# A change to a kernel

A Trainium2 kernel in Tile. Each change is traced through the code before it is run; then its result is given, and at the end why.

## The inputs

From the reference program:

~~~python
kernel_name = 'mk_conv_attn_hybrid_d4_conv_nhwc96_4543e3'
~~~

The reference program's inputs, by name, type and shape:

~~~text
x: float32 [4, 64, 64, 96]
L0_conv_in_proj_w: float32 [384, 96]
L0_conv_conv_w: float32 [192, 1, 3, 3]
L0_conv_conv_b: float32 [192]
L0_conv_x_proj_w: float32 [4, 38, 192]
L0_conv_dt_w: float32 [4, 192, 6]
L0_conv_dt_b: float32 [4, 192]
L0_conv_A_logs: float32 [768, 16]
L0_conv_Ds: float32 [768]
L0_conv_ln_w: float32 [192]
L0_conv_ln_b: float32 [192]
L0_conv_out_proj_w: float32 [96, 192]
L1_conv_in_proj_w: float32 [384, 96]
L1_conv_conv_w: float32 [192, 1, 3, 3]
L1_conv_conv_b: float32 [192]
L1_conv_x_proj_weight: float32 [4, 38, 192]
L1_conv_dt_projs_weight: float32 [4, 192, 6]
L1_conv_dt_projs_bias: float32 [4, 192]
L1_conv_A_logs: float32 [768, 16]
L1_conv_Ds: float32 [768]
L1_conv_ln_gamma: float32 [192]
L1_conv_ln_beta: float32 [192]
L1_conv_out_proj_w: float32 [96, 192]
L2_attn_Wqkv: float32 [96, 288]
L2_attn_bqkv: float32 [288]
L2_attn_Wff: float32 [96, 96]
L2_attn_bff: float32 [96]
L2_ffn_W1: float32 [384, 96]
L2_ffn_b1: float32 [384]
L2_ffn_W2: float32 [96, 384]
L2_ffn_b2: float32 [96]
L3_attn_Wqkv: float32 [96, 288]
L3_attn_bqkv: float32 [288]
L3_attn_Wff: float32 [96, 96]
L3_attn_bff: float32 [96]
L3_ffn_W1: float32 [384, 96]
L3_ffn_b1: float32 [384]
L3_ffn_W2: float32 [96, 384]
L3_ffn_b2: float32 [96]
~~~

## The kernel

This version passes the check below. Parts that the changes do not touch are left out, as marked.

~~~python
from contextlib import ExitStack
import concourse.bass as bass
import concourse.tile as tile
from concourse import mybir
from concourse.masks import make_identity
from concourse._compat import with_exitstack
F32 = mybir.dt.float32
F16 = mybir.dt.float16
BF16 = mybir.dt.bfloat16
F8 = mybir.dt.float8e5
AF = mybir.ActivationFunctionType
ALU = mybir.AluOpType
C = 96
D = 192
N = 16
R = 6
K = 4
HW = 64
L = HW * HW
T = 512
NT = L // T
TB = 1024
NTB = L // TB
J = 3
NG = 2
GN = N // NG
MANUAL = {mybir.EngineType.PE, mybir.EngineType.DVE, mybir.EngineType.Activation, mybir.EngineType.Pool}
POOL_N = (1, 4, 7, 10, 13)
@with_exitstack
def kernel_body(ctx: ExitStack, tc: tile.TileContext, ins, out, layers=(0, 1, 2, 3)):
# ... lines 31 to 37 stand in the diff
    def st(shape, dtype, tag, bufs, name=None):
        return sp.tile(shape, dtype, tag=tag, name=name or tag, bufs=bufs)
    def psB():
        return ps.tile([128, TB], F32, tag="psB", name="psB", bufs=2)
    def psY():
        return ps.tile([128, TB], F32, tag="psY", name="psY", bufs=1)
    def psM(shape):
        return ps.tile(shape, F32, tag="psM", name="psM", bufs=2)
    def rep(shape, name):
# ... lines 47 to 54 stand in the diff
        return st(shape, F32, "thin", 3, name)
    def small(shape, name, dtype=F32):
        return st(shape, dtype, name, 2, name)
    ident = wp.tile([128, 128], F32, tag="ident", name="ident")
    make_identity(nc, ident)
    mhalf = wp.tile([128, 32], F32, tag="mhalf", name="mhalf")
    nc.vector.memset(mhalf, -0.5)
    gmat = wp.tile([C, C], F32, tag="gmat", name="gmat")
    nc.sync.dma_start(gmat, ins["c_gmat"])
    hmask = wp.tile([C, C], F32, tag="hmask", name="hmask")
    nc.sync.dma_start(hmask, ins["c_hmask"])
    m32 = thin([128, 32], "m32")
    nc.vector.tensor_add(m32, ident[:, 0:32], ident[:, 32:64])
    nc.vector.tensor_add(m32, m32, ident[:, 64:96])
# ... lines 69 to 78 stand in the diff
            nc.sync.dma_start(t[64 * i : 64 * i + 64], src.rearrange("(j c) k -> c j k", c=64))
# ... lines 80 to 91 stand in the diff
    W = {li: scan_weights(li) for li in layers if li < 2}
    def conv_weights(li):
        p = f"L{li}_"
        w = {"cb": per_channel("cb", 1, ins[p + "cb"], p + "cb")}
        wf = w["wf"] = st([C, 9, D], F32, "wf", 1)
        nc.sync.dma_start(wf, ins[p + "cw"].partition_broadcast(C))
        wx = thin([C, D], "wx")
        nc.sync.dma_start(wx, ins[p + "win"][:, 0:D])
        nc.vector.tensor_mul(wf, wf, wx.unsqueeze(1).broadcast_to([C, 9, D]))
        wz = w["wz"] = st([C, D], F32, "wz", 1)
        nc.sync.dma_start(wz, ins[p + "win"][:, D:])
        return w
# ... lines 104 to 121 stand in the diff
        ff = st([C + 1, n, C], F32, "w1", 1, "ff")
# ... lines 123 to 129 stand in the diff
            nc.vector.tensor_copy(q, t, saturate=False)
        qkv = st([C + 1, n, 3 * C], F32, "wf", 1, "qkv")
        for a, li in enumerate(at):
            p = f"L{li}_"
            for t, name in ((qkv, "qkv"), (ff, "ff")):
                nc.sync.dma_start(t[0:C, a], ins[p + "w" + name])
                nc.sync.dma_start(t[C : C + 1, a], ins[p + "b" + name])
            quantized(w1[:, a], ins[p + "w1"], [C, 4 * C])
            quantized(w2[:, a], ins[p + "w2"].rearrange("(m p) c -> p m c", p=128), [128, 3, C])
            b1 = small([128, 3], "b1q", F8)
            quantized(b1, ins[p + "b1"], [128, 3])
            nc.vector.tensor_copy(b1f[:, a], b1)
            b2 = small([128, C], "b2q", F8)
            quantized(b2, ins[p + "b2"].partition_broadcast(128), [128, C])
            nc.vector.tensor_copy(b2f[:, a], b2)
        return {li: {"qkv": qkv[:, a], "ff": ff[:, a], "w1": w1[:, a], "w2": w2[:, a], "b1f": b1f[:, a], "b2f": b2f[:, a]}
                for a, li in enumerate(at)}
    def rsqrt(var, n, m, eps):
        t = small([n, m], f"rs{m}")
        nc.vector.tensor_scalar_add(t, var, eps)
        r = small([n, m], f"rstd{m}")
        nc.gpsimd.tensor_tensor(r, t, mhalf[0:n, 0:m], ALU.pow)
        return r
    eps = wp.tile([128, 1], F32, tag="eps", name="eps")
    nc.vector.memset(eps, 1e-5)
    def conv_pieces(w, xin, xc, zg, done):
        norms = []
        for i in range(2):
            stats = small([C, NT, 6], "gst")
            for t in range(NT):
                xb = thin([C, T], "xb")
                nc.sync.dma_start(xb, xin[i][:, t * T : (t + 1) * T])
                if t:
                    yield False
                nc.vector.bn_stats(stats[:, t, :], xb)
            mv = small([C, 2], "gmv")
            nc.vector.bn_aggr(mv, stats)
            yield False
            pm = psM([C, 1])
            nc.tensor.matmul(pm, gmat, mv[:, 0:1], start=True, stop=True)
            yield True
            mean = small([C, 1], "gmean")
            nc.vector.tensor_copy(mean, pm)
            dev = small([C, 1], "gdev")
            nc.vector.tensor_sub(dev, mv[:, 0:1], mean)
            nc.vector.tensor_mul(dev, dev, dev)
            nc.vector.tensor_add(dev, dev, mv[:, 1:2])
            yield False
            pv = psM([C, 1])
            nc.tensor.matmul(pv, gmat, dev, start=True, stop=True)
            yield True
            t = small([C, 1], "grs")
            nc.vector.tensor_scalar_add(t, pv, 1e-5)
            scale = small([C, 1], f"gscale{i}")
            nc.gpsimd.tensor_tensor(scale, t, mhalf[0:C, 0:1], ALU.pow)
            yield False
            shift = small([C, 1], f"gshift{i}")
            nc.vector.scalar_tensor_tensor(shift, mean, -1.0, scale, ALU.mult, ALU.mult)
            norms.append((scale, shift))
        rows = T // HW
        def load(t):
            pads = []
            for i in range(2):
                r0, r1 = t * rows - 1, (t + 1) * rows + 1
                lo, hi = max(r0, 0), min(r1, HW)
                pad = wide([C, rows + 2, HW + 2], "pad")
                nc.vector.memset(pad[:, :, 0:1], 0.0)
                nc.vector.memset(pad[:, :, HW + 1 : HW + 2], 0.0)
                if lo > r0:
                    nc.vector.memset(pad[:, 0, 1 : HW + 1], 0.0)
                if hi < r1:
                    nc.vector.memset(pad[:, rows + 1, 1 : HW + 1], 0.0)
                inner = pad[:, lo - r0 : hi - r0, 1 : HW + 1]
                nc.sync.dma_start(inner, xin[i][:, lo * HW : hi * HW].rearrange("p (r c) -> p r c", c=HW))
                pads.append((pad, inner))
            return pads
        coming = load(0)
        for t in range(NT):
            pads, coming = coming, None
            yield False
            for i in range(2):
                nc.scalar.activation(pads[i][1], pads[i][1], AF.Identity, bias=norms[i][1], scale=norms[i][0])
            yield False
            for j in range(J):
                px = psM([128, T])
                for tap in range(9):
                    for i in range(2):
                        nc.tensor.matmul(
                            px[64 * i : 64 * i + 64], w["wf"][:, tap, 64 * j : 64 * j + 64],
                            pads[i][0][:, tap // 3 : tap // 3 + rows, tap % 3 : tap % 3 + HW],
                            start=(tap == 0), stop=(tap == 8),
                        )
                    yield True
                xo = thin([128, T], "xo")
                nc.scalar.activation(xo, px, AF.Silu, bias=w["cb"][:, j, :])
                pz = psM([128, T])
                for i in range(2):
                    nc.tensor.matmul(
                        pz[64 * i : 64 * i + 64], w["wz"][:, 64 * j : 64 * j + 64],
                        pads[i][0][:, 1 : 1 + rows, 1 : 1 + HW], start=True, stop=True,
                    )
                zo = thin([128, T], "zo")
# ... lines 232 to 234 left out
                if j == J - 1 and t + 1 < NT:
                    coming = load(t + 1)
                if j == J - 1:
                    done[0] += 1
                yield False
    def tail_pieces(w, y, xc, zg, xin, xout, wide=wide, thin=thin, psM=psM):
        U = 256
        for t in range(L // U):
            tt = slice(t * U, (t + 1) * U)
            yu, xu, yt, zu = (wide([128, J, U], n) for n in ("yu", "xu", "yt", "zu"))
            yt = yt.rearrange("p j (q c) -> p (j q c)", q=2).rearrange("p (q i j c) -> p q i j c", q=2, i=2, j=J)
            yn = yu.rearrange("p j c -> p (j c)").rearrange("p (q j i c) -> p q j i c", q=2, j=J, i=2)
            nc.sync.dma_start(yu, y[:, :, tt])
            nc.sync.dma_start(xu, xc[:, :, tt])
            nc.sync.dma_start(zu, zg[:, :, tt])
            yield False
            yield False
            stats = small([128, 2, 2, 6], "yst")
            def statistics(q):
                for i in range(2):
                    nc.vector.bn_stats(stats[:, q, i, :], yt[:, q, i].rearrange("p j c -> p (j c)"))
            for q in range(2):
                tok = slice(q * 128, (q + 1) * 128)
                pt = psM([128, 2, D])
                for j in range(J):
                    o = pt[:, :, 64 * j : 64 * j + 64]
                    nc.tensor.matmul(o, yu[:, j, tok], ident, start=True, stop=False)
                    nc.tensor.matmul(o, xu[:, j, tok], w["dg"][:, j, :], start=False, stop=True)
                yield True
                nc.scalar.copy(yt[:, q], pt.rearrange("p i (j c) -> p i j c", j=J))
                if q:
                    statistics(0)
            yield False
            statistics(1)
            mv = small([128, 4, 2], "ymv")
            for q in range(2):
                for i in range(2):
                    nc.vector.bn_aggr(mv[:, 2 * q + i, :], stats[:, q, i, :])
            yield False
            var = small([128, 4], "yvar")
            nc.scalar.activation(var, mv[:, :, 1], AF.Identity, bias=eps)
            nb = small([128, 4], "ynb")
            nc.scalar.activation(nb, mv[:, :, 0], AF.Copy, scale=-1.0)
            rstd = small([128, 4], "yrstd")
            nc.gpsimd.tensor_tensor(rstd, var, mhalf[:, 0:4], ALU.pow)
            nc.gpsimd.tensor_mul(nb, nb, rstd)
            yield False
            yield False
            def normalize(q):
                for i in range(2):
                    c = 2 * q + i
                    nc.scalar.activation(
                        yn[:, q, :, i, :], yt[:, q, i], AF.Identity, bias=nb[:, c : c + 1], scale=rstd[:, c : c + 1]
                    )
            normalize(0)
            for q in range(2):
                tok = slice(q * 128, (q + 1) * 128)
                at = slice(t * U + q * 128, t * U + (q + 1) * 128)
                xr = thin([C, 2, 128], "xr")
                for i in range(2):
                    nc.sync.dma_start(xr[:, i, :], xin[i][:, at])
                yield False
                pn = psM([128, J, 128])
# ... lines 298 to 303 stand in the diff
                    normalize(1)
                yield True
                xo = thin([C, 2, 128], "xn")
                for i in range(2):
                    half = slice(64 * i, 64 * i + 64)
# ... lines 309 to 316 stand in the diff
            yield False
    def pieces(li, k, t):
        if li == 0:
# ... lines 320 to 336 stand in the diff
            return (
                lambda v: v.rearrange("p (a i b j) -> p i a b j", i=s, j=s, b=HW // s)[:, r],
                lambda o: o.rearrange("p (a b i j) -> p i a b j", i=s, j=s, b=HW // s)[:, r],
            )
        def by_band(a):
            return (
# ... lines 343 to 357 stand in the diff
                nc.sync.dma_start(xp, ins[f"L{li}_xp"][k])
                dtw = st([76, J, 128], F32, "dtw", 1)
                nc.sync.dma_start(dtw[64:76], ins[f"L{li}_dtw"][k])
# ... lines 361 to 376 stand in the diff
            if j == 0:
                pps.append(psM([76, T]))
            nc.tensor.matmul(
                pps[s], order[0][0][:, j, :], xs[j][:, halves[s]], start=(j == 0), stop=(j == J - 1)
# ... lines 381 to 449 stand in the diff
        for n in range(g * GN, (g + 1) * GN):
            for v in (0, 1):
                if v or n in POOL_N:
                    out += [(first + n - g * GN - (1 if v else 3), at, v, n, s) for s in range(2)]
        return sorted(out)
    def spread(task):
        _, at, v, n, s = task
        if s == 0:
            reps[at, v, n] = rep([128, TB], "crep" if v else "brep")
        ss = slice(s * T, (s + 1) * T)
        pc = psM([128, T])
        nc.tensor.matmul(pc, sel[:, n, :], made[at]["parts"][v][:, ss], start=True, stop=True)
        nc.scalar.copy(reps[at, v, n][:, ss], pc)
    def begin(i):
        at, g, j, n = tiles[i]
# ... lines 465 to 471 stand in the diff
    def row(i):
        at, g, j, n = tiles[i]
        if n not in POOL_N:
            for s in range(2):
                ss = slice(s * T, (s + 1) * T)
                nc.tensor.matmul(
                    scanned[i][0][:, ss], sel[:, n, :], made[at]["parts"][0][:, ss], start=True, stop=True
                )
    def decays(i, out):
# ... lines 481 to 492 stand in the diff
        c = j * N + n
        t = blocks[at][2]
        a, bu = (pb, f[:, 1:]) if n in POOL_N else (f[:, 1:], pb)
        nc.vector.tensor_tensor_scan(
            f[:, 1:], a, bu, 0.0 if t == 0 else states[at - 1][:, c : c + 1], ALU.mult, ALU.add
        )
        if t < NTB - 1:
            if at not in states:
                states[at] = st([128, J * N], F32, "state", 2)
            nc.scalar.copy(states[at][:, c : c + 1], f[:, TB : TB + 1])
    def weigh(i):
# ... lines 504 to 539 stand in the diff
        pn = psB()[0:C, 0:T]
        for q in range(4):
# ... lines 542 to 564 stand in the diff
        kvm = thin([C, C], "kvm")
# ... lines 566 to 572 stand in the diff
            nc.tensor.matmul(pv, kvm, qT, start=True, stop=True)
            yT = flow([C + 1, T], "yT")
            nc.gpsimd.memset(yT[C : C + 1, :], 1.0)
            nc.scalar.copy(yT[0:C, :], pv)
# ... lines 577 to 592 stand in the diff
                h16 = flow([128, T], "h16", F16)
                nc.scalar.copy(h16, ph)
                r16 = flow([128, T], "r16", F16)
                nc.vector.tensor_scalar(r16, h16, w["b1f"][:, m : m + 1], 0.0, ALU.add, ALU.max)
                nc.vector.tensor_copy(hq[:, m, :], r16, saturate=False)
            po = psY()[:, 0:T].rearrange("p (q c) -> p q c", c=128)
            for q in range(4):
                for m in range(3):
                    nc.tensor.matmul(
# ... lines 602 to 612 stand in the diff
    xcd, zgd, yd = (
        [dr.tile([128, J, L], F32, tag=f"{n}{ph}", name=f"{n}{ph}") for ph in range(len(phases))]
        for n in ("xcd", "zgd", "yd")
    )
    xd = {(li, b): dr.tile([C, L], F32, tag=f"xd{li}{b}", name=f"xd{li}{b}") for li in (0, 1) for b in range(NB)}
    xof = {b: ins["x"][b] for b in range(NB)}
    xins = []
    for li, pair in phases:
        two = (2 * pair, 2 * pair + 1)
        xins.append([xof[b] for b in two])
        xof.update({b: xd[li, b] for b in two})
    done = [[0] for _ in phases]
    cw, tw = {}, {}
    def conv(ph):
        li = phases[ph][0]
        if li not in cw:
            cw[li] = conv_weights(li)
        yield from conv_pieces(cw[li], xins[ph], xcd[ph], zgd[ph], done[ph])
    def tail(ph, **slots):
        li, pair = phases[ph]
        if li not in tw:
            tw[li] = tail_weights(li)
        yield from tail_pieces(
            tw[li], yd[ph], xcd[ph], zgd[ph], xins[ph], [xd[li, 2 * pair + i] for i in range(2)], **slots
        )
    def behind(ph):
        if ph == 0:
            yield from convs[0]
        if ph + 1 < len(phases) and ph == 0:
            yield from conv(1)
        if ph > 0:
            yield from tail(ph - 1)
            if ph + 1 < len(phases):
                yield from conv(ph + 1)
    blocks = [(ph, k, t) for ph in range(len(phases)) for k in range(K) for t in range(NTB)]
# ... lines 648 to 661 stand in the diff
        aside, holds = None, False
        def advance():
            nonlocal aside, holds
            holds = next(aside, None) if aside is not None else None
            if holds is None:
                aside = None
        rows, group = [], J * GN
        for i in range(-5, end + 4):
            if (i + 5) % group == 0 and i + 5 < end:
                rows += rows_of(*divmod((i + 5) // group, NG))
# ... lines 672 to 687 stand in the diff
                spread(ready.pop(0))
            if 0 <= i < end:
                scan(i)
            if 0 <= i + 2 < end and tiles[i + 2][3] in POOL_N:
                decays(i + 2, scanned[i + 2][0])
            for task in ready:
                spread(task)
            if 0 <= i + 1 < end:
                product(i + 1)
            if 0 <= i < end:
                weigh(i)
            at, place = divmod(i, per)
            if 0 <= i < end:
                if place == 4 and at % (K * NTB) == 0:
                    while aside is not None:
                        advance()
                    aside = behind(blocks[at][0])
# ... lines 705 to 737 stand in the diff
    for _ in tail(len(phases) - 1, wide=rep, thin=flow, psM=bank):
# ... lines 739 to 757 stand in the diff
    x = np.asarray(inputs["x"])
    a["x"] = x.transpose(0, 3, 1, 2).reshape(x.shape[0], C, L)
    names = {
        0: ("x_proj_w", "dt_w", "dt_b", "ln_w", "ln_b"),
        1: ("x_proj_weight", "dt_projs_weight", "dt_projs_bias", "ln_gamma", "ln_beta"),
    }
    for li, (xp, dtw, dtb, lnw, lnb) in names.items():
        g = {k: np.asarray(inputs[f"L{li}_conv_{k}"]) for k in
             ("in_proj_w", "conv_w", "conv_b", xp, dtw, dtb, "A_logs", "Ds", lnw, lnb, "out_proj_w")}
        p = f"L{li}_"
        a[p + "win"] = g["in_proj_w"].T
        a[p + "cw"] = g["conv_w"].reshape(D, 9).T
        a[p + "cb"] = g["conv_b"].reshape(D, 1)
        px, pd = g[xp].reshape(K, R + 2 * N, J, 64), g[dtw].reshape(K, J, 64, R)
        both = np.zeros((K, 128, J, 76), np.float32)
        back = np.zeros((K, 12, J, 128), np.float32)
        for i in range(2):
            half = slice(64 * i, 64 * i + 64)
            both[:, half, :, 16 * i : 16 * i + 16] = px[:, R : R + N].transpose(0, 3, 2, 1)
            both[:, half, :, 32 + 16 * i : 48 + 16 * i] = px[:, R + N :].transpose(0, 3, 2, 1)
            both[:, half, :, 64 + R * i : 64 + R * (i + 1)] = px[:, :R].transpose(0, 3, 2, 1)
            back[:, R * i : R * (i + 1), :, half] = pd.transpose(0, 3, 1, 2)
        a[p + "xp"], a[p + "dtw"] = both, back
        a[p + "dtb"] = g[dtb].T
        a[p + "alog"] = g["A_logs"].reshape(K, D, N)
        a[p + "ds"] = g["Ds"].reshape(K, D).T
        a[p + "lnw"] = g[lnw].reshape(D, 1)
        a[p + "lnb"] = g[lnb].reshape(D, 1)
        a[p + "ow"] = g["out_proj_w"].T
    for li in (2, 3):
        p, q = f"L{li}_", f"L{li}_attn_"
        a[p + "wqkv"] = np.asarray(inputs[q + "Wqkv"])
        a[p + "bqkv"] = np.asarray(inputs[q + "bqkv"]).reshape(1, 3 * C)
        a[p + "wff"] = np.asarray(inputs[q + "Wff"])
        a[p + "bff"] = np.asarray(inputs[q + "bff"]).reshape(1, C)
        q = f"L{li}_ffn_"
        a[p + "w1"] = np.asarray(inputs[q + "W1"]).T
        a[p + "b1"] = np.asarray(inputs[q + "b1"]).reshape(3, 128).T
        a[p + "w2"] = np.asarray(inputs[q + "W2"]).T
        a[p + "b2"] = np.asarray(inputs[q + "b2"])
    a["c_gmat"] = np.kron(np.eye(C // 3), np.full((3, 3), 1.0 / 3.0)).astype(np.float32)
    a["c_hmask"] = np.kron(np.eye(C // 16), np.full((16, 16), 0.25)).astype(np.float32)
    return {k: np.ascontiguousarray(v) for k, v in a.items()}
def build(a, layers=(0, 1, 2, 3)):
    import concourse.bacc as bacc
    import numpy as np
    nc = bacc.Bacc("TRN2", target_bir_lowering=False, num_devices=1)
    arrays = {f"in_{k}": v for k, v in a.items()}
    aps = {
        k: nc.dram_tensor(f"in_{k}", v.shape, mybir.dt.from_np(v.dtype), kind="ExternalInput").ap()
        for k, v in a.items()
    }
    out = nc.dram_tensor("out_0", (a["x"].shape[0], L, C), F32, kind="ExternalOutput").ap()
    with tile.TileContext(nc) as tc:
        kernel_body(tc, aps, out, layers=layers)
    return nc, arrays
def kernel(**inputs):
    from concourse.bass_utils import run_bass_kernel_spmd as run
    a = lay_out(inputs)
    nc, arrays = build(a)
    r = run(nc, [arrays], core_ids=[0])
    return r.results[0]["out_0"].reshape(a["x"].shape[0], HW, HW, C)
~~~

## The check

Each version is built for the chip and then run in the instruction-level simulator with its race detector on. The run must end, and the outputs must be finite and agree with the reference within bounds. A version can fail by a data race, a semaphore race, a deadlock, NaN or inf, wrong values, a read of memory that it has not written, or a refusal by the build. The simulator fills memory that was never written with NaN and refuses most reads of bytes that still belong to an earlier tile. Tile gives a tile its slot at its first write; tiles of one tag take their slots in the order in which the code first writes them, while other ready work may be reordered; a deadlock over slots is found when the kernel is built.

## Change 1, to the kernel above

~~~diff
--- before.py
+++ after.py
@@ -31,7 +31,6 @@
     nc = tc.nc
     NB = out.shape[0]
     wp = ctx.enter_context(tc.tile_pool(name="wp", bufs=1))
-    big = ctx.enter_context(tc.tile_pool(name="big", bufs=1))
     sp = ctx.enter_context(tc.tile_pool(name="sp", bufs=1))
     ps = ctx.enter_context(tc.tile_pool(name="ps", bufs=1, space=bass.MemoryType.PSUM))
     dr = ctx.enter_context(tc.tile_pool(name="dr", bufs=1, space=bass.MemoryType.DRAM))
@@ -47,8 +46,8 @@
         return st(shape, F32, "rep", 11, name)
     def flow(shape, name, dtype=F32):
         return st(shape, dtype, "flow", 6, name)
-    def raw(shape, name):
-        return st(shape, F32, "raw", 1, name)
+    def part(shape, name):
+        return st(shape, F32, "part", 4, name)
     def wide(shape, name):
         return st(shape, F32, "wide", 4, name)
     def thin(shape, name):
@@ -69,10 +68,13 @@
     nc.vector.tensor_add(m32, m32, ident[:, 96:128])
     sel = wp.tile([96, N, 128], BF16, tag="sel", name="sel")
     for i in range(2):
-        nc.vector.tensor_copy(
-            sel[:, :, 64 * i : 64 * i + 64],
-            m32[0:96, N * i : N * i + N].unsqueeze(2).broadcast_to([96, N, 64]),
-        )
+        for h in range(2):
+            nc.vector.tensor_copy(
+                sel[:, i::2, 64 * h : 64 * h + 64],
+                m32[0:96, N * i + h : N * i + N : 2].unsqueeze(2).broadcast_to([96, N // 2, 64]),
+            )
+    fold = wp.tile([128, 64], F32, tag="fold", name="fold")
+    nc.vector.tensor_add(fold, ident[:, 0:64], ident[:, 64:128])
     def per_channel(name, cols, src, tag):
         t = wp.tile([128, J, cols], F32, tag=tag, name=tag)
         for i in range(2):
@@ -80,12 +82,14 @@
         return t
     def scan_weights(li):
         p = f"L{li}_"
-        a = wp.tile([128, K, J, N], F32, tag=p + "a", name=p + "a")
-        for i in range(2):
+        a = wp.tile([128, K, J, N // 2], F32, tag=p + "a", name=p + "a")
+        for h in range(2):
             for k in range(K):
-                nc.sync.dma_start(
-                    a[64 * i : 64 * i + 64, k], ins[p + "alog"][k].rearrange("(j c) n -> c j n", c=64)
-                )
+                for j in range(J):
+                    nc.sync.dma_start(
+                        a[64 * h : 64 * h + 64, k, j],
+                        ins[p + "alog"][k].rearrange("(j c) (q h) -> h j c q", c=64, h=2)[h, j],
+                    )
         nc.scalar.activation(a, a, AF.Exp)
         nc.vector.tensor_scalar_mul(a, a, -1.0)
         return {"a": a, "dtb": per_channel("dtb", K, ins[p + "dtb"], p + "dtb")}
@@ -104,18 +108,15 @@
     def tail_weights(li):
         p = f"L{li}_"
         lnw, lnb, ds = (per_channel(n, m, ins[p + n], p + n) for n, m in (("lnw", 1), ("lnb", 1), ("ds", K)))
-        ow = thin([128, J, C], "ow")
-        w1, w2 = (st([128, J, C], F32, n, 1) for n in ("w1", "w2"))
+        ow = st([128, J, C], F32, "w1", 1, "ow")
         dsum = small([128, J, 1], "dsum")
         dg = st([128, J, 128], F32, "dg", 1)
         for i in range(2):
             nc.sync.dma_start(ow[64 * i : 64 * i + 64], ins[p + "ow"].rearrange("(j c) o -> c j o", c=64))
         nc.vector.reduce_sum(dsum, ds, axis=mybir.AxisListType.X)
         for j in range(J):
-            nc.vector.tensor_scalar_mul(w1[:, j, :], ow[:, j, :], lnw[:, j, :])
-            nc.vector.tensor_scalar_mul(w2[:, j, :], ow[:, j, :], lnb[:, j, :])
             nc.vector.tensor_scalar_mul(dg[:, j, :], ident, dsum[:, j, :])
-        return {"w1": w1, "w2": w2, "dg": dg}
+        return {"ow": ow, "lnw": lnw, "lnb": lnb, "dg": dg}
     def mlp_weights():
         at = [li for li in layers if li >= 2]
         n = len(at)
@@ -123,7 +124,7 @@
         w1 = st([C, n, 4 * C], F8, "wz", 1, "w1q")
         w2 = st([128, n, 3, C], F8, "dg", 1, "w2q")
         b1f = small([128, n, 3], "b1f")
-        b2f = st([128, n, C], F32, "w2", 1, "b2f")
+        b2f = st([128, n, C], F32, "dtw", 1, "b2f")
         def quantized(q, src, shape):
             t = wide(shape, "wq")
             nc.sync.dma_start(t, src)
@@ -298,6 +299,11 @@
                 for j in range(J):
                     nc.tensor.transpose(pn[:, j, :], yn[:, q, j].rearrange("p i c -> p (i c)"), ident)
                 yield True
+                for j in range(J):
+                    nc.scalar.activation(
+                        pn[:, j, :], pn[:, j, :], AF.Identity, bias=w["lnb"][:, j, :], scale=w["lnw"][:, j, :]
+                    )
+                yield True
                 gt = thin([128, J, 128], "gt")
                 nc.vector.tensor_mul(gt, pn, zu[:, :, tok])
                 if q == 0:
@@ -309,8 +315,7 @@
                     po = psM([C, 128])
                     nc.tensor.matmul(po, ident[0:C, 0:C], xr[:, i, :], start=True, stop=False)
                     for j in range(J):
-                        nc.tensor.matmul(po, w["w1"][half, j, :], gt[half, j, :], start=False, stop=False)
-                        nc.tensor.matmul(po, w["w2"][half, j, :], zu[half, j, tok], start=False, stop=(j == J - 1))
+                        nc.tensor.matmul(po, w["ow"][half, j, :], gt[half, j, :], start=False, stop=(j == J - 1))
                     yield True
                     nc.scalar.copy(xo[:, i, :], po)
                     nc.sync.dma_start(xout[i][:, at], xo[:, i, :])
@@ -320,17 +325,22 @@
             if k in (0, 2):
                 tt = t if k == 0 else NTB - 1 - t
                 img = lambda v: v[:, tt * TB : (tt + 1) * TB]
-                return img, [(lambda v: v if k == 0 else v[:, ::-1], lambda o: o)]
+                view = lambda v: v if k == 0 else v[:, ::-1]
+                return img, [(view, lambda o: o)], lambda py, v: [
+                    (py[:, s * T : (s + 1) * T], view(v)[:, s * T : (s + 1) * T]) for s in range(2)
+                ]
             cols = TB // HW
             tt = t if k == 1 else NTB - 1 - t
             img = lambda v: v.rearrange("p (h w) -> p h w", w=HW)[:, :, tt * cols : (tt + 1) * cols]
             def view(v):
                 v = v.rearrange("p h w -> p w h")
                 return v if k == 1 else v[:, ::-1, ::-1]
-            return img, [(view, lambda o: o.rearrange("p (w h) -> p w h", h=HW))]
+            return img, [(view, lambda o: o.rearrange("p (w h) -> p w h", h=HW))], lambda py, v: [
+                (py[:, s * T : (s + 1) * T], view(v)[:, s * cols // 2 : (s + 1) * cols // 2]) for s in range(2)
+            ]
         img = lambda v: v[:, t * TB : (t + 1) * TB]
         if k == 0:
-            return img, [(lambda v: v, lambda o: o)]
+            return img, [(lambda v: v, lambda o: o)], None
         s = 1 << k
         n = TB // (s * HW)
         def by_row(r):
@@ -343,15 +353,19 @@
                 lambda v: v.rearrange("p (a i b j) -> p a b i j", i=s, j=s, b=HW // s)[:, a],
                 lambda o: o.rearrange("p (a b i j) -> p a b i j", i=s, j=s, b=HW // s)[:, a],
             )
-        return img, [by_row(r) for r in range(s)] if s < n else [by_band(a) for a in range(n)]
+        def resumed(py, v):
+            v = v.rearrange("p (a i b j) -> p a b i j", i=s, j=s, b=HW // s)
+            return [(py[:, a * TB // n : (a + 1) * TB // n], v[:, a]) for a in range(n)]
+        return img, [by_row(r) for r in range(s)] if s < n else [by_band(a) for a in range(n)], resumed
+    def imaged(li, k, v):
+        return v.rearrange("p (h w) -> p h w", h=HW) if li == 0 and k in (1, 3) else v
     def prepare(ph, k, t):
         li = phases[ph][0]
-        img, views = pieces(li, k, t)
-        p = {"views": views, "img": img, "dus": [], "deltas": []}
-        xs, deltas = p["dus"], p["deltas"]
+        img, views, resumed = pieces(li, k, t)
+        p = {"views": views, "img": img, "resumed": resumed, "dus": [None] * J, "deltas": [None] * J}
+        xs, deltas = [], []
         halves = [slice(s * T, (s + 1) * T) for s in range(2)]
         raws, pps, cuts, rests, pds = [], [], [], [], []
-        held = {}
         def weights():
             if t == 0:
                 xp = st([128, J, 76], F32, "xp", 1)
@@ -361,16 +375,14 @@
                 order[0] = (xp, dtw)
         def load(j):
             if k == 0:
-                xs.append(st([128, TB], F32, "xs", 5))
+                xs.append(st([128, TB], F32, "xs", 3))
                 nc.sync.dma_start(xs[j], img(xcd[ph][:, j, :]))
                 return
-            r = raw([128, TB], "xraw")
-            if li == 0 and k in (1, 3):
-                r = r.rearrange("p (h w) -> p h w", h=HW)
+            r = imaged(li, k, st([128, TB], F32, "delta", 3, "xraw"))
             nc.sync.dma_start(r, img(xcd[ph][:, j, :]))
             raws.append(r)
         def permute(j):
-            xs.append(st([128, TB], F32, "xs", 5))
+            xs.append(st([128, TB], F32, "xs", 3))
             for src, dst in views:
                 nc.scalar.copy(dst(xs[j]), src(raws[j]))
         def project(s, j):
@@ -381,69 +393,72 @@
             )
         def cut0(s):
             if s == 0:
-                p["parts"] = [st([96, TB], BF16, "spB", 2), st([96, TB], BF16, "spC", 1)]
-                held["dts"] = raw([128, TB], "dts")
-                cuts.append(held["dts"][0:64].bitcast(BF16)[:, 0 : 3 * T].rearrange("p (q t) -> p q t", q=3))
-            else:
-                cuts.append(st([64, 3, T], BF16, "cut", 1))
-            nc.scalar.copy(held["dts"][64:76, halves[s]], pps[s][64:76])
+                p["parts"] = [st([96, TB], BF16, "spB", 2), st([96, TB], BF16, "spC", 2)]
+            cuts.append(st([64, 3, T], BF16, "cut", 1))
+            rests.append(thin([76, T], "rest"))
+            nc.scalar.copy(rests[s][64:76], pps[s][64:76])
             nc.scalar.copy(cuts[s][:, 0, :], pps[s][0:64])
         def cut1(s):
-            rests.append(thin([64, T], "rest"))
-            nc.vector.tensor_sub(rests[s], pps[s][0:64], cuts[s][:, 0, :])
+            nc.vector.tensor_sub(rests[s][0:64], pps[s][0:64], cuts[s][:, 0, :])
         def cut2(s):
-            nc.scalar.copy(cuts[s][:, 1, :], rests[s])
+            nc.scalar.copy(cuts[s][:, 1, :], rests[s][0:64])
         def cut3(s):
-            nc.gpsimd.tensor_sub(cuts[s][:, 2, :], rests[s], cuts[s][:, 1, :])
+            nc.gpsimd.tensor_sub(cuts[s][:, 2, :], rests[s][0:64], cuts[s][:, 1, :])
             for q in range(3):
                 for v in range(2):
                     nc.sync.dma_start(
                         p["parts"][v][32 * q : 32 * q + 32, halves[s]], cuts[s][32 * v : 32 * v + 32, q, :]
                     )
-        def steps(m):
+        def steps(s, j):
             pds.append(psM([128, T]))
             nc.tensor.matmul(
-                pds[m], order[0][1][64:76, m // 2, :], held["dts"][64:76, halves[m % 2]], start=True, stop=True
+                pds[-1], order[0][1][64:76, j, :], rests[s][64:76], start=True, stop=True
             )
-        def biased(m):
-            if m % 2 == 0:
-                deltas.append(st([128, TB], F32, "delta", 4))
+        def biased(s, j):
+            if s == 0:
+                deltas.append(st([128, TB], F32, "delta", 3))
             nc.scalar.activation(
-                deltas[m // 2][:, halves[m % 2]], pds[m], AF.Identity, bias=W[li]["dtb"][:, m // 2, k : k + 1]
+                deltas[j][:, halves[s]], pds[J * s + j], AF.Identity, bias=W[li]["dtb"][:, j, k : k + 1]
             )
         def softplus():
             for j in range(J):
                 nc.scalar.activation(deltas[j], deltas[j], AF.Softplus)
         def inputs(j):
             nc.gpsimd.tensor_mul(xs[j], deltas[j], xs[j])
+        def twice(j):
+            for key, of in (("deltas", deltas), ("dus", xs)):
+                p[key][j] = [st([128, TB], F32, "dup", 12, key[:-1]) for _ in range(2)]
+                for i in range(2):
+                    for h in range(2):
+                        nc.sync.dma_start(p[key][j][i][64 * h : 64 * h + 64], of[j][64 * i : 64 * i + 64])
         plan = {}
         def at(place, what, *arg):
             plan.setdefault(place, []).append((what, *arg))
-        at(28, weights)
+        base = 24 if k == 0 else 10
+        at(base - 4, weights)
         if k == 0:
             for j in range(J):
-                at(29 + j // 2, load, j)
+                at(base - 3 + j // 2, load, j)
         else:
-            at(10, load, 0)
-            at(14, permute, 0)
-            at(14, load, 1)
-            at(18, permute, 1)
-            at(18, load, 2)
-            at(31, permute, 2)
+            for j in range(J):
+                at(j * (j + 1) // 2, load, j)
+                at(6 + 2 * j, permute, j)
         for s in range(2):
             for j in range(J):
-                at(31 + s + j, project, s, j)
-            at(34 + s, cut0, s)
-            at(35 + s, cut1, s)
-            at(36 + s, cut2, s)
-            at(37 + s, cut3, s)
-        for m in range(2 * J):
-            at(36 + m, steps, m)
-            at(37 + m, biased, m)
-        at(42, softplus)
+                at(base + s + j, project, s, j)
+            at(base + 3 + s, cut0, s)
+            at(base + 4 + s, cut1, s)
+            at(base + 5 + s, cut2, s)
+            at(base + 6 + s, cut3, s)
+            for j in range(J):
+                at(base + 5 + J * s + j, steps, s, j)
+                at(base + 6 + J * s + j, biased, s, j)
+        at(base + 12, softplus)
         for j in range(J):
-            at(43 + j, inputs, j)
-        return p, plan
+            at(base + 13 + j, inputs, j)
+        for j, place in enumerate((32, 40, 47)):
+            at(max(place, base + 16 + j), twice, j)
+        return p, plan, range(base - 1, base + 13)
     def rows_of(at, g):
         first = (at * NG + g) * J * GN
         out = []
@@ -465,7 +480,7 @@
         f = flow([128, TB + 1], "f")
         pb = psB()
         if n in POOL_N:
-            nc.gpsimd.tensor_mul(f[:, 1:], made[at]["dus"][j], reps[at, 0, n])
+            nc.gpsimd.tensor_mul(f[:, 1:], made[at]["dus"][j][n % 2], reps[at, 0, n])
         else:
             decays(i, f[:, 1:])
         scanned[i] = (pb, f)
@@ -481,12 +496,12 @@
         at, g, j, n = tiles[i]
         ph, k, t = blocks[at]
         nc.scalar.activation(
-            out, made[at]["deltas"][j], AF.Exp, scale=W[phases[ph][0]]["a"][:, k, j, n : n + 1]
+            out, made[at]["deltas"][j][n % 2], AF.Exp, scale=W[phases[ph][0]]["a"][:, k, j, n // 2 : n // 2 + 1]
         )
     def product(i):
         at, g, j, n = tiles[i]
         if n not in POOL_N:
-            nc.vector.tensor_mul(scanned[i][0], scanned[i][0], made[at]["dus"][j])
+            nc.vector.tensor_mul(scanned[i][0], scanned[i][0], made[at]["dus"][j][n % 2])
     def scan(i):
         at, g, j, n = tiles[i]
         pb, f = scanned[i]
@@ -504,36 +519,54 @@
         at, g, j, n = tiles[i]
         f = scanned[i][1]
         nc.gpsimd.tensor_mul(f[:, 0:TB], f[:, 1:], reps[at, 1, n])
+    def recall(i):
+        at, g, j, n = tiles[i]
+        ph, k, t = blocks[at]
+        if k:
+            sums[at, j] = imaged(phases[ph][0], k, part([128, TB], "yold"))
+            nc.sync.dma_start(sums[at, j], made[at]["img"](yd[ph][:, j, :]))
+    def resume(i):
+        at, g, j, n = tiles[i]
+        py = sums[at, g, j] = psY()
+        if g == 0 and blocks[at][1] == 0:
+            return
+        old = sums.pop((at, j))
+        if g == 0:
+            parts = made[at]["resumed"](py, old)
+        else:
+            parts = [(py[:, s * T : (s + 1) * T], old[:, s * T : (s + 1) * T]) for s in range(2)]
+        for o, v in parts:
+            nc.tensor.matmul(o, ident, v, start=True, stop=False)
     def gather(i):
         at, g, j, n = tiles[i]
-        if n == g * GN:
-            sums[at, g, j] = psY()
         py = sums[at, g, j]
-        f = scanned.pop(i)[1]
+        two = [scanned.pop(e)[1] for e in (i - 1, i)]
+        fresh = g == 0 and blocks[at][1] == 0 and n == 1
         for s in range(2):
             ss = slice(s * T, (s + 1) * T)
-            nc.tensor.matmul(py[:, ss], ident, f[:, ss], start=(n == g * GN), stop=(n == g * GN + GN - 1))
+            for e in range(2):
+                nc.tensor.matmul(
+                    py[64 * e : 64 * e + 64, ss], fold, two[e][:, ss],
+                    start=fresh, stop=(n == g * GN + GN - 1),
+                )
             yield
     def flush(i):
         at, g, j, n = tiles[i]
         ph, k, t = blocks[at]
-        if (ph, j) not in y:
-            y[ph, j] = big.tile([128, L], F32, tag=f"y{j}", name=f"y{j}")
         py = sums.pop((at, g, j))
-        yb = made[at]["img"](y[ph, j])
+        if g < NG - 1:
+            sums[at, j] = part([128, TB], "ysum")
+            nc.scalar.copy(sums[at, j], py)
+            return
+        yb = imaged(phases[ph][0], k, part([128, TB], "ynew"))
         for src, dst in made[at]["views"]:
-            yv = src(yb)
-            if k == 0 and g == 0:
-                nc.vector.tensor_copy(yv, dst(py))
-            else:
-                nc.vector.tensor_add(yv, dst(py), yv)
-        if k == K - 1 and t == NTB - 1 and g == NG - 1:
-            nc.sync.dma_start(yd[ph][:, j, :], y[ph, j])
+            nc.scalar.copy(src(yb), dst(py))
+        nc.sync.dma_start(made[at]["img"](yd[ph][:, j, :]), yb)
     def token_norm(xt):
         mv = small([128, 32, 2], "tmv")
         for q in range(32):
             ts = small([128, 6], "tst")
-            nc.vector.bn_stats(ts, xt[:, q, :])
+            nc.vector.bn_stats(ts, xt[q // 8][:, q % 8, :])
             nc.vector.bn_aggr(mv[:, q, :], ts)
         return mv, rsqrt(mv[:, :, 1], 128, 32, 1e-5)
     def normed_block(xt, t, mv, rstd):
@@ -542,23 +575,25 @@
             a = 4 * t + q
             tn = thin([128, C], "tn")
             nc.vector.tensor_scalar(
-                tn, xt[:, a, :], mv[:, a, 0:1], rstd[:, a : a + 1], ALU.subtract, ALU.mult
+                tn, xt[t // 2][:, a % 8, :], mv[:, a, 0:1], rstd[:, a : a + 1], ALU.subtract, ALU.mult
             )
             nc.tensor.transpose(pn[:, q * 128 : (q + 1) * 128], tn, ident)
         return pn
     def attention(li, xt):
         w = W[li]
         mv, rstd = token_norm(xt)
-        tnT = big.tile([C + 1, L], F32, tag="y1", name="tnT")
-        nc.gpsimd.memset(tnT[C : C + 1, :], 1.0)
+        tnT = [st([C + 1, TB], F32, "dup", 12, "tnT") for _ in range(NTB)]
+        for tn in tnT:
+            nc.gpsimd.memset(tn[C : C + 1, :], 1.0)
         pkv = psY()[0:C, 0:C]
         for t in range(NT):
             pn = normed_block(xt, t, mv, rstd)
-            nc.scalar.copy(tnT[0:C, t * T : (t + 1) * T], pn)
+            tn = tnT[t // 2][:, t % 2 * T : t % 2 * T + T]
+            nc.scalar.copy(tn[0:C], pn)
             for q in range(4):
                 a = 4 * t + q
                 pk = psM([128, 2 * C])
-                nc.tensor.matmul(pk, tnT[:, a * 128 : (a + 1) * 128], w["qkv"][:, C:], start=True, stop=True)
+                nc.tensor.matmul(pk, tn[:, q * 128 : (q + 1) * 128], w["qkv"][:, C:], start=True, stop=True)
                 kv = flow([128, 2 * C], "kv")
                 nc.scalar.copy(kv, pk)
                 nc.tensor.matmul(pkv, kv[:, 0:C], kv[:, C:], start=(a == 0), stop=(a == 31))
@@ -566,7 +601,7 @@
         nc.vector.tensor_mul(kvm, pkv, hmask)
         for t in range(NT):
             pq = psB()[0:C, 0:T]
-            nc.tensor.matmul(pq, w["qkv"][:, 0:C], tnT[:, t * T : (t + 1) * T], start=True, stop=True)
+            nc.tensor.matmul(pq, w["qkv"][:, 0:C], tnT[t // 2][:, t % 2 * T : t % 2 * T + T], start=True, stop=True)
             qT = flow([C, T], "qT")
             nc.scalar.copy(qT, pq)
             pv = psM([C, T])
@@ -577,16 +612,16 @@
             po = psM([128, 4, 128])
             for q in range(4):
                 nc.tensor.matmul(po[:, q, 0:C], yT[:, q * 128 : (q + 1) * 128], w["ff"], start=True, stop=True)
-            xb = xt[:, 4 * t : 4 * t + 4, :]
+            xb = xt[t // 2][:, t % 2 * 4 : t % 2 * 4 + 4, :]
             nc.vector.tensor_add(xb, po[:, :, 0:C], xb)
     def feed_forward(li, xt):
         w = W[li]
         mv, rstd = token_norm(xt)
         for t in range(NT):
             pn = normed_block(xt, t, mv, rstd)
-            tq = st([C, T], F8, "delta", 4, "tq")
+            tq = st([C, T], F8, "delta", 3, "tq")
             nc.vector.tensor_copy(tq, pn, saturate=False)
-            hq = st([128, 3, T], F8, "delta", 4, "hq")
+            hq = st([128, 3, T], F8, "delta", 3, "hq")
             for m in range(3):
                 ph = psM([128, T])
                 nc.tensor.matmul(ph, w["w1"][:, m * 128 : (m + 1) * 128], tq, start=True, stop=True)
@@ -602,11 +637,11 @@
                         po[:, q, 0:C], hq[:, m, q * 128 : (q + 1) * 128], w["w2"][:, m, :],
                         start=(m == 0), stop=(m == 2),
                     )
-            o16 = st([128, 4, C], F16, "xs", 5, "o16")
+            o16 = st([128, 4, C], F16, "xs", 3, "o16")
             nc.scalar.copy(o16, po[:, :, 0:C])
-            ob = st([128, 4, C], F16, "xs", 5, "ob")
+            ob = st([128, 4, C], F16, "xs", 3, "ob")
             nc.vector.tensor_add(ob, o16, w["b2f"].unsqueeze(1).broadcast_to([128, 4, C]))
-            xb = xt[:, 4 * t : 4 * t + 4, :]
+            xb = xt[t // 2][:, t % 2 * 4 : t % 2 * 4 + 4, :]
             nc.vector.tensor_add(xb, ob, xb)
     pairs = NB // 2
     phases = [(li, pair) for li in (0, 1) if li in layers for pair in range(pairs)]
@@ -648,14 +683,13 @@
     tiles = [(at, g, j, n) for at in range(len(blocks)) for g in range(NG) for j in range(J)
              for n in range(g * GN, (g + 1) * GN)]
     per = NG * J * GN
-    made, reps, sums, states, scanned, y, order = {}, {}, {}, {}, {}, {}, [None]
+    made, reps, sums, states, scanned, order = {}, {}, {}, {}, {}, [None]
     end = len(tiles)
-    FIRST, LAST = 31, 43
     with tc.manual_schedule(engines=MANUAL):
         convs = [conv(0)]
         while done[0][0] < TB // T:
             next(convs[0])
-        made[0], plan = prepare(*blocks[0])
+        made[0], plan, kept = prepare(*blocks[0])
         for place in sorted(plan):
             for what, *arg in plan[place]:
                 what(*arg)
@@ -672,16 +706,17 @@
             ready, rows = rows[:2], rows[2:]
             while rows and rows[0][0] <= i:
                 ready.append(rows.pop(0))
-            first = 0 <= i - 2 < end and tiles[i - 2][3] % GN == 0
-            adding = gather(i - 2) if 0 <= i - 2 < end else iter(())
+            adding = gather(i - 2) if 0 <= i - 2 < end and tiles[i - 2][3] % 2 else iter(())
+            if 0 <= i + 7 < end and tiles[i + 7][1] == 0 and tiles[i + 7][3] == 0:
+                recall(i + 7)
             if 0 <= i + 2 < end:
                 begin(i + 2)
-            if not first:
-                next(adding, None)
+            if 0 <= i - 3 < end and tiles[i - 3][3] % GN == GN - 1:
+                flush(i - 3)
+            next(adding, None)
             if ready:
                 spread(ready.pop(0))
-            if not first:
-                next(adding, None)
+            next(adding, None)
             if 0 <= i + 2 < end:
                 row(i + 2)
             if ready:
@@ -705,33 +740,33 @@
                 plan = {}
                 if at + 1 < len(blocks):
                     if place == 0:
-                        made[at + 1], nexts = prepare(*blocks[at + 1])
+                        made[at + 1], nexts, kept = prepare(*blocks[at + 1])
                     plan = nexts
                     ph1, k1, t1 = blocks[at + 1]
                     if place == min(plan):
                         need = (t1 + 1) * TB // T if k1 == 0 else NT
                         while done[ph1][0] < need:
                             advance()
-                    if place == FIRST - 1:
+                    if place == kept[0]:
                         while holds:
                             advance()
                 for what, *arg in plan.get(place, ()):
                     what(*arg)
-                if aside is not None and not (plan and FIRST - 1 <= place <= LAST):
-                    for _ in range(2 if done[0][0] < NT else 1):
+                if aside is not None and not (plan and place in kept):
+                    for _ in range(2 if done[0][0] < NT or i % 2 == 0 else 1):
                         advance()
-            if 0 <= i - 3 < end and tiles[i - 3][3] % GN == GN - 1:
-                flush(i - 3)
+            if 0 <= i - 2 < end and tiles[i - 2][3] % GN == 0:
+                resume(i - 2)
             for _ in adding:
                 pass
         while aside is not None:
             advance()
-    banks = []
+    count = [0]
     def bank(shape):
-        if not banks:
-            b = psB()
-            banks.extend((b[:, 0:T], b[:, T:]))
-        b = banks.pop()[0 : shape[0]]
+        count[0] += 1
+        if count[0] % 2:
+            return psM(shape)
+        b = psB()[0 : shape[0], 0:T]
         if len(shape) == 2:
             return b[:, 0 : shape[1]]
         return b[:, 0 : shape[1] * shape[2]].rearrange("p (a b) -> p a b", b=shape[2])
@@ -739,19 +774,20 @@
         pass
     W.update(mlp_weights())
     for b in range(NB):
-        xt = big.tile([128, 32, C], F32, tag="y0", name="xt")
+        xt = [st([128, 8, C], F32, "dup", 12, "xt") for _ in range(NTB)]
         for t in range(NT):
             xb = rep([C, T], "xb")
             nc.sync.dma_start(xb, xof[b][:, t * T : (t + 1) * T])
             pt = psM([128, 4, 128])
             for q in range(4):
                 nc.tensor.transpose(pt[:, q, 0:C], xb[:, q * 128 : (q + 1) * 128], ident[0:C, 0:C])
-            nc.scalar.copy(xt[:, 4 * t : 4 * t + 4, :], pt[:, :, 0:C])
+            nc.scalar.copy(xt[t // 2][:, t % 2 * 4 : t % 2 * 4 + 4, :], pt[:, :, 0:C])
         for li in (2, 3):
             if li in layers:
                 attention(li, xt)
                 feed_forward(li, xt)
-        nc.sync.dma_start(out[b].rearrange("(a p) c -> p a c", p=128), xt)
+        for t in range(NTB):
+            nc.sync.dma_start(out[b, t * TB : (t + 1) * TB].rearrange("(a p) c -> p a c", p=128), xt[t])
 def lay_out(inputs):
     import numpy as np
     a = {}
~~~

### Trace

1. The diff, hunk by hunk.
- Pool `big` goes. Tag `raw` goes; tag `part` arrives with 4 slots.
- `sel` is refilled by state parity, and `fold` [128,64] is new.
- `a` shrinks to N//2 columns, loaded by stride-2 DMAs.
- `tail_weights` keeps `ow` under tag "w1"; `b2f` moves to tag "dtw".
- The tail gets ScalarE affines in place on `pn`, and `w2` matmuls leave.
- `pieces` returns a third value, used to write old sums into PSUM.
- `prepare`: "xs" 3 slots, "delta" 3, "spC" 2, "cut" 1, new "dup" 12, and new places from `base`.
- `begin`, `decays` and `product` index by `n % 2`.
- `recall` and `resume` are new; `gather` works on pairs; `flush` writes DRAM.
- Attention and FFN use lists of "dup" tiles.
- The main loop is reordered; `bank` alternates psM and psB.

2. Does the new meaning of a tile agree across operands? `sel[:, i::2, 64h:...]` takes `m32[0:96, N*i + h : N*i + N : 2]`. Tile n=2q+i therefore carries image i, with state 2q+h in half h. `twice` copies image i into both halves of `p[key][j][i]`, and `a` holds `(q h)` in half h at column q, read as `n // 2`. For n=5: image 1, states 4 and 5. `gather` folds `two[e]` onto partitions 64e, e=0 being the even tile. These agree.

3. "dup" has 12 slots and a block takes 3×4. Could the next block overwrite slots in use? `twice(0)` sits at 32 or 40, and the last j=0 tile is 31, whose product is issued at i=30. `twice(1)` sits at 40 or 41, after tile 39's product at 38. `twice(2)` sits at 47, after tile 47's product at 46. Each slot group is past its readers in program order.

4. "part" with 4 slots. By iteration within a block, the first writes run yold0 (-7), yold1 (1), ynew2 of the previous block (2), yold2 (9), ysum0 (10), ysum1 (18), ysum2 (26), ynew0 (34), yold0' (41), ynew1 (42). yold1's slot is free before ysum1, read by `resume` at i=10. yold0' takes ysum0's, read at 26. ynew1 takes ysum1's, read at 34. No cycle here.

5. "flow" with 6 slots. For odd o, f[o-1] is gathered at i=o+2. f[o+5] is begun at i=o+3 and reuses that slot. It closes.

6. psY has one slot. `flush(i-3)` copies out earlier in the iteration than `resume(i-2)`. The fresh case starts at n=1 on two disjoint quadrant pairs of each bank. The slot order holds.

7. Space. Added: 49152 (dup) + 16384 (part) + 2048 (spC) + 256 (fold) = 67840 bytes. Removed: 49152 (y0..y2) + 4096 (raw) + 8192 (xs) + 4096 (delta) + 1152 (w2) + 768 (a) = 67456. Net growth is 384 bytes. A rough total from the printed tags is near 209.5 kB plus about 2 kB of small tiles, against about 208 KiB. It appears to fit.

8. Now tag "cut". `cut0` holds `cuts.append(st([64, 3, T], BF16, "cut", 1))` for both s. Before, s=0 lived in `held["dts"]` and only s=1 used the single slot. Is `cuts[0]` finished before `cuts[1]` is first written? The places are
`at(base + 3 + s, cut0, s)`, `at(base + 4 + s, cut1, s)`, `at(base + 5 + s, cut2, s)`, `at(base + 6 + s, cut3, s)`.
For block 0, base=24:
- place 27: `cut0(0)` writes `cuts[0][:, 0, :]` on ScalarE and takes the slot;
- place 28: `cut1(0)` reads it on VectorE, then `cut0(1)` does `nc.scalar.copy(cuts[1][:, 0, :], ...)`, which needs the only slot;
- place 29: `cut2(0)` does `nc.scalar.copy(cuts[0][:, 1, :], rests[0][0:64])`;
- place 30: `cut3(0)` has GpSimd write `cuts[0][:, 2, :]`, and six-DMA traffic for s=0 and s=1 in turn reads the cuts.
The slot frees only after `cut3(0)`'s DMAs. These need `cut2(0)`, a ScalarE instruction written after `cut0(1)`'s copy.

9. Can ScalarE run `cut2(0)` first? Plan calls, including those for `made[0]`, run inside `with tc.manual_schedule(engines=MANUAL)`, and `MANUAL` names `Activation`. Read as keeping code order on those engines, `cut0(1)` blocks the queue head and `cut2(0)` behind it never issues. The PSUM page says the ScalarE queue is strict FIFO, so nothing passes it at run time either. The one escape would be a scheduler hoisting `cut2(0)`; the body of `manual_schedule` is not printed. Step 8's "six-DMA traffic" should read six DMAs per s; the order argument is unchanged. Every later block has the same spacing (base=10: 13, 14, 15, 16).

10. PSUM bits in `resume`. `nc.tensor.matmul(o, ident, v, start=True, stop=False)` runs once per part. For li=0 the parts are 512 columns, one bank each. For li=1, k=1: s=2, n=8, so `py[:, a * TB // n : ...]` is 128 columns and four parts share a bank. The Trainium skill's PSUM page says a first matmul clears the bits of the whole 2 KiB bank over its quadrants. Parts 0 to 2 thus lose their bits to part 3, and `gather` with `start=False` overwrites their old sums. For k=2 there are two parts per bank, and the first is lost; k=3 has one per bank. Layer 1 therefore loses earlier directions' sums on a chip.

11. DRAM order. `recall` of j=0 is issued 7 iterations before its block. The previous k's last j=0 flush is issued 14 before. Each read is written after its write, on DRAM tiles that Tile tracks.

12. In the tail, ScalarE writes `pn` in fp32 on PSUM, and VectorE then takes one PSUM input. Both are legal for those engines.

13. Weighing. Two faults stand: a one-slot cycle over "cut" in the first block's preparation, found while building, and cleared accumulation bits in layer 1. The build comes first, so a slot deadlock is forecast.

Verdict before the run: it deadlocks (chance of passing: 4 in 100).

### Result

The version deadlocked.

~~~text
DeadlockException: Deadlock detected!
Tile xp_3765 (needed by I-3766, InstDMACopy from kernel.py::372) is waiting for a slot of tag 'xp' (without tag= or offset=, a tile's tag is its name) of pool 'sp' (bufs=1); all of that tag's slots are held by xp_466.
Tile dtw_3767 (needed by I-3768, InstDMACopy from kernel.py::374) is waiting for a slot of tag 'dtw' (without tag= or offset=, a tile's tag is its name) of pool 'sp' (bufs=1); all of that tag's slots are held by dtw_468.
Tile wf_21297 (needed by I-21298, InstDMACopy from kernel.py::101) is waiting for a slot of tag 'wf' (without tag= or offset=, a tile's tag is its name) of pool 'sp' (bufs=1); all of that tag's slots are held by wf_175.
Tile wz_21302 (needed by I-21303, InstDMACopy from kernel.py::106) is waiting for a slot of tag 'wz' (without tag= or offset=, a tile's tag is its name) of pool 'sp' (bufs=1); all of that tag's slots are held by wz_180.
Tile ow_44628 (needed by I-44631, InstDMACopy from kernel.py::115) is waiting for a slot of tag 'w1' of pool 'sp' (bufs=1); all of that tag's slots are held by ow_14596.
Tile cut_491 (needed by I-494, InstTensorCopy from kernel.py::400) is waiting for a slot of tag 'cut' (without tag= or offset=, a tile's tag is its name) of pool 'sp' (bufs=1); all of that tag's slots are held by cut_485.
Tile psM_508 (needed by I-509, InstMatmult from kernel.py::414) is waiting for a slot of tag 'psM' (without tag= or offset=, a tile's tag is its name) of pool 'ps' (bufs=2); all of that tag's slots are held by psM_479, psM_496.
If the tiles on a line above must be live at the same time, raise bufs= for their tag or give some of them another tag.
  line 853, in kernel: nc, arrays = build(a)
  line 847, in build: with tile.TileContext(nc) as tc:
~~~

## Trying a fix

Steps 8 and 9 found it: cut_491 is `cuts[1]`, barred by cut_485, `cuts[0]`; psM_479 and psM_496 are the two `pps`. Moving s=1 three places later cures it and keeps base=24 clear of `spread`'s psM needs. Step 10's PSUM starts are mended too.

~~~diff
--- before.py
+++ after.py
@@ -446,9 +446,9 @@
         for s in range(2):
             for j in range(J):
-                at(base + s + j, project, s, j)
-            at(base + 3 + s, cut0, s)
-            at(base + 4 + s, cut1, s)
-            at(base + 5 + s, cut2, s)
-            at(base + 6 + s, cut3, s)
+                at(base + J * s + j, project, s, j)
+            at(base + 3 + J * s, cut0, s)
+            at(base + 4 + J * s, cut1, s)
+            at(base + 5 + J * s, cut2, s)
+            at(base + 6 + J * s, cut3, s)
             for j in range(J):
                 at(base + 5 + J * s + j, steps, s, j)
@@ -536,6 +536,6 @@
         else:
             parts = [(py[:, s * T : (s + 1) * T], old[:, s * T : (s + 1) * T]) for s in range(2)]
-        for o, v in parts:
-            nc.tensor.matmul(o, ident, v, start=True, stop=False)
+        for c, (o, v) in enumerate(parts):
+            nc.tensor.matmul(o, ident, v, start=(c % (len(parts) // 2) == 0), stop=False)
     def gather(i):
         at, g, j, n = tiles[i]
~~~

At base + 6, `cut3(0)` is now issued before `cut0(1)`, so the single cut slot can free. The last spreads, at place 28, wait only for `cut1(0)`, which VectorE can reach. Tag sizes stay as they were. Each PSUM bank gets one start in `resume`; later parts overwrite cleared elements. The remaining risks are the SBUF total, near its limit, and faults in the new DRAM sums or left-out lines. Chance of passing: 70 in 100.

The patched version passed the check.

The run confirms that both hunks together pass; no run tested either alone, and the patched version was not run on a chip. The patch cures the fault and gives up overlap: s=1 starts three places after s=0, not one. "psM_479 and psM_496 are the two `pps`" is false: counting tiles and instructions, they are `pps[1]` and the first `pds`. "wait only for `cut1(0)`" is too strong: place 28's second spread also waits for the first one's copy. "Moving s=1 three places later" miscounts: its projections and cuts move two places later, to three places after those of s=0, and its `steps` and `biased` stay where they were. Nor is base=24 wholly clear of `spread`: at place 28 both `pps` are open and the spreads wait for a slot, but that wait can end.

## Why change 1 failed

The code decides this case: on an in-order engine, a first write that waits for a slot must not stand in front of work that the slot's release needs. Before the change, s=0 used the bitcast `held["dts"]` and only s=1 took "cut", which protected the same one-place spacing.

For the second fault, step 10's, the rule is one start per bank and quadrant while sums in that bank are still open. Its effect alone was not run.

On a chip. The build stops while the instructions are being ordered, so no program exists and nothing reaches a chip.

The trace in hindsight. Steps 8 and 9 decided it; the result settles that `cut2(0)` was not hoisted past `cut0(1)`, which step 9 had left to the unprinted body of `manual_schedule`.

Recounted: places 27 to 30 and 13 to 16, the iterations of the part tiles' first writes, 67840 against 67456 bytes, four 128-column parts per bank at k=1, and the `twice` places all hold. The patched version built with tag sizes unchanged, so step 7's conclusion that the space fits holds; its total near 209.5 kB stays an estimate.

Step 13 counted two faults. A count of the places gives a likely third, over psM: with base=24 and the old one-place spacing, the spreads of place 26 would need a slot while both `pps` are open, ahead of `project(0, 2)` on TensorE. The patched version opens `pps[1]` at place 27, after `project(0, 2)`. Neither this nor step 10's finding was run alone.

To carry over. When a buffer used by one of two staggered stages is moved onto a tag with one slot shared by both, write out the places on each in-order engine and check that the first stage's last use, its DMAs included, does not depend on work coded behind the second stage's first write on the same engine, or on other work that must wait for that write. Work coded later on another engine can still run if nothing in front of it there waits for that write.
